# A change to a kernel

A Trainium2 kernel in raw Bass. Each change is traced through the code before it is run; then its result is given, and at the end why.

## The inputs

The reference program's inputs, by name, type and shape:

~~~text
x: float32 [2, 512, 512]
ctx_2048: float32 [2, 1024, 512]
mask_BxS2_bk0: bool [2, 1024]
mask_BxS2_ff1: float32 [2, 1024]
L0_attn_Wq: float32 [512, 512]
L0_attn_Wk: float32 [512, 512]
L0_attn_Wv: float32 [512, 512]
L0_attn_Wo: float32 [512, 512]
L0_ffn_gate_weight: float32 [16, 512]
L0_ffn_e_score_correction_bias: float32 [16]
L0_ffn_gate_proj: float32 [16, 352, 512]
L0_ffn_up_proj: float32 [16, 352, 512]
L0_ffn_down_proj: float32 [16, 512, 352]
L0_ffn_shared_gate_w: float32 [704, 512]
L0_ffn_shared_up_w: float32 [704, 512]
L0_ffn_shared_down_w: float32 [512, 704]
L1_attn_w_in: float32 [3072, 512]
L1_attn_w_out: float32 [512, 2048]
L1_attn_rms_w: float32 [512]
L1_xattn_Wq: float32 [512, 512]
L1_xattn_bq: float32 [512]
L1_xattn_Wk: float32 [512, 512]
L1_xattn_bk: float32 [512]
L1_xattn_Wv: float32 [512, 512]
L1_xattn_bv: float32 [512]
L1_xattn_Wqf: float32 [64, 32]
L1_xattn_Wkf: float32 [64, 32]
L1_xattn_Wo: float32 [512, 512]
L1_xattn_bo: float32 [512]
L1_ffn_w_shared1: float32 [512, 352]
L1_ffn_w_shared2: float32 [352, 512]
L1_ffn_w1: float32 [8, 512, 352]
L1_ffn_w2: float32 [8, 352, 512]
L1_ffn_w_router: float32 [512, 8]
~~~

## The kernel

This version passes the check below. Parts that the changes do not touch are left out, as marked.

~~~python
from contextlib import ExitStack
import concourse.bass as bass
from concourse import mybir
F32 = mybir.dt.float32
F32R = mybir.dt.float32r
BF16 = mybir.dt.bfloat16
U8 = mybir.dt.uint8
ALU = mybir.AluOpType
ACT = mybir.ActivationFunctionType
AX = mybir.AxisListType
P = 128
B, T, D = 2, 512, 512
NTOK = B * T
NT = NTOK // P
TT = T // P
KD = D // P
SC = 1024
CT = SC // P
INNER = 352
ITILES = [(0, 128), (128, 128), (256, 96)]
LN_EPS, RMS_EPS = 1e-5, 1e-6
MASKED = -1e30
SEM_START = 16384
class Mark:
    def __init__(self, sem, value, loop, back=0):
        self.sem, self.value, self.loop, self.back = sem, value, loop, back
class Loop:
    def __init__(self, n, start):
        self.n, self.start, self.per, self.index, self.over = n, start, {}, None, False
class Queue:
    ENGINES = ("pe", "act", "dve", "pool")
    def __init__(self, nc, sems):
        self.nc, self.sems = nc, sems
        self.engines = {"pe": nc.tensor, "act": nc.scalar, "dve": nc.vector, "pool": nc.gpsimd,
                        "sp": nc.sync}
        self.count = {s: 0 for s in sems}
        self.notes = {}
        self.loop_ = None
        self.dry = False
        self.seen = {e: {} for e in self.engines}
        for s in self.ENGINES:
            nc.sync.sem_inc(sems[s], SEM_START)
            self.count[s] = SEM_START
    def note(self, key, *marks):
        self.notes[key] = tuple(marks)
    def at(self, key):
        return self.notes.get(key, ())
    def _value(self, m):
        if m.loop is None:
            return m.value, None
        lp = m.loop
        if lp.over or m.back and lp is not self.loop_:
            return lp.start[m.sem] + (lp.n - 1) * lp.per.get(m.sem, 0) + m.value, None
        return lp.start[m.sem] + m.value - m.back * lp.per.get(m.sem, 0), lp
    def wait(self, eng, *marks):
        if self.dry:
            return
        most = {}
        for m in marks:
            v, lp = self._value(m)
            key = (m.sem, lp)
            most[key] = max(most.get(key, 0), v)
        for (s, lp), v in most.items():
            if self.seen[eng].get((s, lp), -1) >= v:
                continue
            self.seen[eng][(s, lp)] = v
            per = lp.per.get(s, 0) if lp else 0
            assert v > 0, (s, v)
            self.engines[eng].wait_ge(self.sems[s], lp.index * per + v if per else v)
            if per and eng in ("sp", "pool"):
                self.engines[eng].sem_inc(self.sems["passed"], 1)
    def op(self, eng, make, *waits, sem=None, by=1):
        sem = sem or eng
        if not self.dry:
            self.wait(eng, *waits)
            make(self.engines[eng]).then_inc(self.sems[sem], by)
        self.count[sem] += by
        base = self.loop_.start[sem] if self.loop_ else 0
        return Mark(sem, self.count[sem] - base, self.loop_)
    def quiet(self, eng, make, *waits):
        if not self.dry:
            self.wait(eng, *waits)
            make(self.engines[eng])
    def load(self, sem, make, *waits):
        return self.op("sp", make, *waits, sem=sem, by=16)
    def loop(self, n, body):
        lp = Loop(n, dict(self.count))
        before = dict(self.notes)
        self.loop_, self.dry = lp, True
        body(0)
        lp.per = {s: self.count[s] - lp.start[s] for s in self.count}
        ended = self.notes
        self.count = dict(lp.start)
        self.dry = False
        self.notes = dict(before)
        for k, marks in ended.items():
            back = tuple(Mark(m.sem, m.value, lp, 1) for m in marks if m.loop is lp)
            if back:
                self.notes[k] = before.get(k, ()) + back
        with self.nc.Fori(0, n) as i:
            lp.index = i
            body(i)
        assert all(self.count[s] - lp.start[s] == lp.per[s] for s in self.count)
        lp.over, self.loop_ = True, None
        self.count = {s: lp.start[s] + n * lp.per[s] for s in self.count}
        for seen in self.seen.values():
            for s, of in list(seen):
                if of is lp:
                    del seen[(s, of)]
    def fence(self):
        self.wait("sp", *[Mark(s, v, None) for s, v in self.count.items() if v and s != "fence"])
        told = self.op("sp", lambda e: e.nop(), sem="fence")
        for e in self.engines:
            if e != "sp":
                self.wait(e, told)
        self.notes = {}
def program(nc, t):
    ctx = ExitStack()
    with ctx:
        sems = {s: ctx.enter_context(nc.semaphore(f"s_{s}")) for s in
                ("pe", "act", "dve", "pool", "x", "small", "w", "w2", "ctx", "out", "turn0", "turn1", "fence", "passed")}
        q = Queue(nc, sems)
        bank = [ctx.enter_context(nc.psum_tensor(f"bank{i}", [P, 512], F32)) for i in range(8)]
        def sb(name, shape, dt=F32, scope=ctx):
            return scope.enter_context(nc.sbuf_tensor(name, [P] + list(shape), dt))
        X = sb("X", [NT, D])
        YH, YL = sb("YH", [KD, NTOK], F32R), sb("YL", [KD, NTOK], F32R)
# ... lines 128 to 140 left out
        m2 = q.op("pool", lambda e: e.affine_select(
            out=causal[:, :], in_=causal[:, :], compare_op=ALU.is_ge, fill=MASKED, base=0,
            pattern=[[-1, P]], channel_multiplier=1), zero2)
        m3 = q.op("dve", lambda e: e.tensor_copy(identb[:, :], ident[:, :]), m1)
        q.wait("pe", m1, m2, m3)
        attention(k, "a0", t["a0_qkv"], t["a0_wo"], heads=4, qtiles=1, hd=32)
        memory_attention(k, t["ctxT"], t["ctx"], t["mem_mask"])
# ... lines 148 to 154 left out
        end = q.load("out", lambda e: e.dma_start(
            t["out"].rearrange("b (t p) d -> p (b t) d", p=P), X[:, :, :]), *q.at("x"))
        q.wait("sp", end)
        q.fence()
def split(q, eng, hi, lo, src, *waits, scale=None, bias=None):
    hi32 = hi.bitcast(F32)
    if bias is not None:
        m = q.op("act", lambda e: e.activation(hi, src, ACT.Identity, bias=bias), *waits)
        return q.op(eng, lambda e: e.scalar_tensor_tensor(
            out=lo, in0=src, scalar=bias, in1=hi32, op0=ALU.add, op1=ALU.subtract), m)
    if scale is not None:
        m = q.op("act", lambda e: e.activation(hi, src, ACT.Copy, scale=scale), *waits)
        return q.op(eng, lambda e: e.scalar_tensor_tensor(
            out=lo, in0=src, scalar=scale, in1=hi32, op0=ALU.mult, op1=ALU.subtract), m)
    m = q.op("act", lambda e: e.activation(hi, src, ACT.Copy), *waits)
    return q.op(eng, lambda e: e.tensor_tensor(lo, src, hi32, ALU.subtract), m)
def splits(q, eng, parts, *waits, scale=1.0):
    for hi, _, src in parts:
        m = q.op("act", lambda e: e.activation(hi, src, ACT.Copy, scale=scale), *waits)
    for hi, lo, src in parts:
        last = q.op(eng, lambda e: e.scalar_tensor_tensor(
            out=lo, in0=src, scalar=scale, in1=hi.bitcast(F32), op0=ALU.mult, op1=ALU.subtract), m)
    return last
def product(q, out, lhs, rhs, *waits, first=True, last=True, check=True):
    n = len(lhs)
    m = None
    for i, ((lh, ll), (rh, rl)) in enumerate(zip(lhs, rhs)):
        for j, (a, b) in enumerate(((lh, rh), (lh, rl), (ll, rh))):
            make = lambda e: e.matmul(out, a, b, start=first and i == 0 and j == 0,
                                      stop=last and i == n - 1 and j == 2,
                                      skip_group_check=not check)
            if i == n - 1 and j == 2:
                m = q.op("pe", make, *waits)
            else:
                q.quiet("pe", make, *waits)
            waits = ()
    return m
class NormBuffers:
    def __init__(self, k, scope, name, n, y=None, rms=False):
        sb = lambda nm, shape: k["sb"](f"{name}_{nm}", shape, F32, scope)
        self.stats, self.moments, self.var = sb("stats", [n, 6]), sb("moments", [n, 2]), sb("var", [n])
        self.root, self.inv, self.u = sb("root", [n]), sb("inv", [n]), sb("u", [n])
        self.y = [sb(f"y{i}", [D])[:, :] for i in range(min(n, 4))] if y is None else y
        if rms:
            self.w, self.ln, self.shift = sb("w", [KD]), sb("ln", [n]), sb("shift", [n])
def inverse_root(q, f, *waits):
    v, r, u = f.var[:, :], f.inv[:, :], f.u[:, :]
    m = q.op("act", lambda e: e.activation(f.root[:, :], v, ACT.Sqrt), *waits)
    m = q.op("dve", lambda e: e.reciprocal(r, f.root[:, :]), m)
    m = q.op("dve", lambda e: e.tensor_tensor(u, r, r, ALU.mult), m)
    m = q.op("dve", lambda e: e.tensor_tensor(u, u, v, ALU.mult), m)
    m = q.op("dve", lambda e: e.tensor_scalar(u, u, -0.5, 1.5, ALU.mult, ALU.add), m)
    return q.op("dve", lambda e: e.tensor_tensor(r, r, u, ALU.mult), m)
def norm(k, f, n, x, yh, yl, rms=None):
    q, bank, ident = k["q"], k["bank"], k["ident"]
    def stats(of, *waits):
        ms = [q.op("dve", lambda e: e.bn_stats(f.stats[:, i, :], of(i)), *waits) for i in range(n)]
        even, odd = f.stats[:, :, 1:3], f.stats[:, :, 4:6]
        dif, mean, var = f.u[:, :], f.moments[:, :, 0], f.moments[:, :, 1]
        m = q.op("dve", lambda e: e.tensor_tensor(f.moments[:, :, :], even, odd, ALU.add), ms[-1])
        d = q.op("dve", lambda e: e.tensor_tensor(dif, even[:, :, 0], odd[:, :, 0], ALU.subtract))
        v = q.op("dve", lambda e: e.tensor_scalar(var, var, 1.0 / D, None, ALU.mult), m)
        d = q.op("dve", lambda e: e.tensor_tensor(dif, dif, dif, ALU.mult), d)
        q.op("dve", lambda e: e.tensor_scalar(mean, mean, 0.5, None, ALU.mult))
        return q.op("dve", lambda e: e.scalar_tensor_tensor(
            out=var, in0=dif, scalar=0.25, in1=var, op0=ALU.mult, op1=ALU.add), d, v)
# ... lines 221 to 224 left out
    if rms is not None:
# ... lines 226 to 234 left out
        shifted = q.op("dve", lambda e: e.tensor_scalar(f.ln[:, :], f.ln[:, :], 1.0, None, ALU.add), m, neg)
        q.wait("act", got)
        q.wait("dve", got)
    slots = len(f.y)
    ys = []
    def centre(i):
        ys.append(q.op("dve", lambda e: e.tensor_scalar(f.y[i % slots], x(i), f.moments[:, i, 0:1],
                                                        f.inv[:, i:i + 1], ALU.subtract, ALU.mult),
                       m_inv, *q.at(f"ny{i % slots} read")))
# ... lines 244 to 246 left out
    last = None
# ... lines 248 to 275 left out
def attention(k, name, w_qkv, w_out, heads, qtiles, hd, rotary=None, rms=None):
    q, bank, X, YH, YL = k["q"], k["bank"], k["X"], k["YH"], k["YL"]
# ... lines 278 to 283 left out
    raw = sb("raw", [KD, max(cols, 512)])
    WH, WL = sb("WH", [qtiles + 3, KD, P], F32R), sb("WL", [qtiles + 3, KD, P], F32R)
    o_tile = lambda r: qtiles + 2 if r == 0 else r - 1
    QH, QL = sb("QH", [qtiles, NTOK], F32R), sb("QL", [qtiles, NTOK], F32R)
    KH, KL = sb("KH", [heads, NTOK], F32R), sb("KL", [heads, NTOK], F32R)
    VH, VL = sb("VH", [heads, NT, P], F32R), sb("VL", [heads, NT, P], F32R)
    SLOTS = 3
    E = [sb(f"E{i}", [1280]) for i in range(SLOTS)]
    PHL = sb("PHL", [4, 1280], F32R)
    PH, PL = [PHL[:, i, :] for i in range(2)], [PHL[:, 2 + i, :] for i in range(2)]
# ... lines 294 to 307 left out
    ym = q.at("y")
# ... lines 309 to 315 left out
    SR, TR, OB = 4, 3, 7
# ... lines 317 to 320 left out
    def body(j):
# ... lines 322 to 357 left out
        def projected(c, b):
            nonlocal n
            bk, n = n % 8, n + 1
            a = slice(b * T, b * T + T)
            m = product(q, bank[bk][:, :], [w(c, kk) for kk in range(KD)], [y(kk, a) for kk in range(KD)],
                        ready[c], *ym, *q.at(f"bank{bk} read"))
            q.note(f"W{c} read", m)
            return bk, m
        def tile(c):
            for b in range(B):
                bk, m = projected(c, b)
                a = slice(b * T, b * T + T)
                if c < qtiles:
                    done[c, b] = split(q, "dve", QH[:, c, a], QL[:, c, a], bank[bk][:, :], m,
                                       *q.at(f"Q{c} read"), scale=scale)
                else:
                    done[c, b] = splits(q, "dve", [(KH[ps, h, a], KL[ps, h, a], bank[bk][ps, :])
                                                   for h, ps in head_rows], m, *q.at("K read"))
                q.note(f"bank{bk} read", done[c, b])
        def tile_to_rotate(c):
            f = E[slot(c)]
            for b in range(B):
                bk, m = projected(c, b)
                m = q.op("act", lambda e: e.activation(f[:, b * T:b * T + T], bank[bk][:, :], ACT.Copy), m,
                         *q.at(f"E{slot(c)} read"))
                q.note(f"bank{bk} read", m)
            for x in range(4):
                turned[c] = q.load(f"turn{slot(c)}", lambda e: e.dma_start(
                    swapped[slot(c)][32 * x:32 * x + 32, :], f[32 * (x ^ 1):32 * (x ^ 1) + 32, 0:NTOK]),
                    m, *q.at(f"swapped{slot(c)} read"))
        def value_tile():
            for b in range(B):
                bk, m = projected(qtiles + 1, b)
                evac[b] = q.op("act", lambda e: e.activation(E[1][:, b * T:b * T + T], bank[bk][:, :], ACT.Copy),
                               m, *q.at("E1 read"))
                q.note(f"bank{bk} read", evac[b])
# ... lines 394 to 422 left out
        taken, wo = 0, []
        def ring():
            nonlocal taken
            taken += 1
            return (taken - 1) % SR
        o = lambda x, r: x[:, o_tile(r), :, :].rearrange("p k n -> p (k n)")
        def output_weights(r):
            wo.append(split(q, "pool", o(WH, r), o(WL, r), raw[:, r, 0:D], wo_in,
                            *q.at(f"W{o_tile(r)} read")))
            q.note("raw read", *wo)
        def output(g):
            bk = ring()
            a = slice(g * P, g * P + P)
            m = product(q, bank[bk][:, :], [(QH[:, r, a], QL[:, r, a]) for r in range(qtiles)],
                        [(o(WH, r), o(WL, r)) for r in range(qtiles)], *wo,
                        *[OUT[r, g // TT] for r in range(qtiles)], *q.at(f"bank{bk} read"))
            add = q.op("dve", lambda e: e.tensor_tensor(X[:, g, :], bank[bk][:, :], X[:, g, :],
                                                        ALU.add), m, *q.at("x"))
            q.note(f"bank{bk} read", add)
            return m, add
        def scores(n):
            b, r, h = jobs[n]
            for ci, chunk in enumerate(chunks):
                bk = sbank[n, ci] = ring()
                for i, off in chunk:
# ... lines 448 to 450 left out
                    product(q, bank[bk][:, off:off + w_], [(QH[:, r, qs], QL[:, r, qs])],
                            [(KH[:, h, ks], KL[:, h, ks])], done[r, b], done[qtiles, b],
                            *q.at(f"bank{bk} read"), last=False)
                    S[n, ci] = q.op("pe", lambda e: e.matmul(
                        bank[bk][:, off + i * P:off + w_], identb[:, :], causal[:, :],
# ... lines 456 to 471 left out
        def normalise(n):
            sl = (n + 1) % SLOTS
            m = q.op("dve", lambda e: e.reciprocal(inv[:, sl, :], total[:, sl, :]), *EX[n],
                     *NRM.get((n - SLOTS, 3), ()), *q.at(f"inv{sl} read"))
            for i in range(TT):
                a = slice(e_at[i], e_at[i] + P * (i + 1))
                NRM[n, i] = (q.op("pool", lambda e: e.tensor_scalar(
                    E[sl][:, a], E[sl][:, a], inv[:, sl, i:i + 1], 0.0, ALU.mult, ALU.add), m),)
            q.note(f"inv{sl} read", *NRM[n, 3])
        def transposes(n):
            sl = (n + 1) % SLOTS
            for ci, chunk in enumerate(tchunks):
# ... lines 484 to 492 left out
                a = slice(at, at + size)
                TP[n, ci] = split(q, "dve", PH[n % 2][:, a], PL[n % 2][:, a], bank[bk][:, 0:size],
                                  m, *q.at(f"P{n % 2} read"))
                q.note(f"bank{bk} read", TP[n, ci])
            q.note(f"E{sl} read", m)
        def values(n):
            b, r, h = jobs[n]
            for ci, chunk in enumerate(tchunks):
                for sblk, _ in chunk:
# ... lines 502 to 504 left out
                    m = product(q, bank[OB][:, sblk * P:T], [v], [(PH[n % 2][:, a], PL[n % 2][:, a])],
                                TP[n, ci], done["v", b], *(q.at("bank7 read") if h == 0 else ()),
                                first=h == 0 and sblk == 0, last=h == heads - 1 and ci == 2)
            q.note(f"P{n % 2} read", m)
            if h == heads - 1:
                a = slice(b * T, b * T + T)
                OUT[r, b] = split(q, "dve", QH[:, r, a], QL[:, r, a], bank[OB][:, :], m)
                q.note("bank7 read", OUT[r, b])
        J = len(jobs)
# ... lines 514 to 541 left out
def memory_attention(k, ctxT, ctx_rows, mask):
    q, bank, X, YH, YL = k["q"], k["bank"], k["X"], k["YH"], k["YL"]
# ... lines 544 to 549 left out
    CH, CL = sb("CH", [KD, SC], F32R), sb("CL", [KD, SC], F32R)
    RH, RL = sb("RH", [CT, D], F32R), sb("RL", [CT, D], F32R)
# ... lines 552 to 554 left out
    E = [sb(f"E{i}", [SC]) for i in range(2)]
    PH, PL = [sb(f"PH{i}", [SC], F32R) for i in range(2)], [sb(f"PL{i}", [SC], F32R) for i in range(2)]
    top, total = sb("top", [NT, 2]), sb("total", [NT, 2])
    nb, inv = sb("nb", [NT]), sb("inv", [NT])
    m_in = [q.load("small", lambda e: e.dma_start(
        ma[:, b, :], mask[b].rearrange("(a n) -> a n", a=1).broadcast_to([P, SC]))) for b in range(B)][-1]
    z = q.op("pool", lambda e: e.memset(ones[:, :], 0.0))
    z = q.op("pool", lambda e: e.memset(ones[0:1, :], 1.0), z)
    mm, vm, cm, rm = {}, {}, {}, {}
    def load_context(b):
        cl = [q.load(sem, lambda e: e.dma_start(craw[:, a, :], ctxT[b, :, a, :]), *q.at("craw read"))
              for sem, a in (("ctx", slice(0, 2)), ("w", slice(2, 4)))]
        rl = q.load("w2", lambda e: e.dma_start(rraw[:, :, :], ctx_rows[b]), *q.at("rraw read"))
        return cl, rl
    def masks(b):
        m = q.op("pool", lambda e: e.tensor_copy(mf[:, :], ma[:, b, :]), m_in, *q.at("mf read"))
        mm[b] = q.op("pool", lambda e: e.tensor_scalar(mb[:, b, :], mf[:, :], -MASKED, MASKED, ALU.mult,
                                                       ALU.add), m)
        return m
    def valid_(b, m):
        vm[b] = q.op("dve", lambda e: e.tensor_reduce(valid[:, b:b + 1], mf[:, :], AX.X, ALU.max), m)
        q.note("mf read", vm[b])
    def split_context(b, cl, engines):
        ms = []
        for kk in range(KD):
            ms.append(split(q, engines[kk], CH[:, kk, :], CL[:, kk, :], craw[:, kk, :], cl[kk // 2],
                            *q.at("C read")))
        q.note("craw read", *ms)
        cm[b] = ms
    def split_rows(b, rl):
        ms = [split(q, ("pool", "dve")[c % 2], RH[:, c, :], RL[:, c, :], rraw[:, c, :], rl, *q.at("R read"))
              for c in range(CT)]
        q.note("rraw read", *ms[-2:])
        rm[b] = ms[-2:]
    cl, rl = load_context(0)
    kept = masks(0)
    f = NormBuffers(k, s, "m_n", NT)
    split_context(0, cl, ["pool"] * KD)
    norm(k, f, NT, lambda i: X[:, i, :], YH, YL)
    ym = q.at("y")
    valid_(0, kept)
    EX, TP, IM = {}, {}, {}
    def scores(i):
        b = i // TT
        for h in range(2):
            bk = (2 * i + h) % 4
            a = slice(h * 512, h * 512 + 512)
            ts = slice(i * P, i * P + P)
            product(q, bank[bk][:, :], [(YH[:, kk, ts], YL[:, kk, ts]) for kk in range(KD)],
                    [(CH[:, kk, a], CL[:, kk, a]) for kk in range(KD)], *cm[b], *ym,
                    *q.at(f"bank{bk} read"), last=False)
            sm = q.op("pe", lambda e: e.matmul(bank[bk][:, :], ones[:, :], mb[:, b, a], start=False,
                                               stop=True), mm[b], z)
# ... lines 608 to 621 left out
    def transposes(i):
        for h in range(2):
# ... lines 624 to 629 left out
            a = slice(h * 512, h * 512 + 512)
            TP[i] = split(q, "dve", PH[i % 2][:, a], PL[i % 2][:, a], bank[bk][:, :], m,
                          *q.at(f"mP{i % 2} read"))
            q.note(f"bank{bk} read", TP[i])
# ... lines 634 to 672 left out
    s.close()
def router_ranks(q, sb, name, v, shape, top, *waits):
    n = shape[-1]
    before, ge = sb(f"{name}_before", shape), [sb(f"{name}_ge{i}", shape) for i in range(2)]
    m = q.op("dve", lambda e: e.memset(before[:, :, :], 0.0), *waits)
    yield
    for d in range(1, n):
        g = ge[d % 2][:, :, 0:n - d]
        m1 = q.op("dve", lambda e: e.tensor_tensor(g, v[:, :, 0:n - d], v[:, :, d:n], ALU.is_ge), m)
        yield
        m2 = q.op("dve", lambda e: e.tensor_tensor(before[:, :, d:n], before[:, :, d:n], g, ALU.subtract), m1)
        yield
        m = q.op("dve", lambda e: e.scalar_tensor_tensor(
            out=before[:, :, 0:n - d], in0=g, scalar=1.0, in1=before[:, :, 0:n - d], op0=ALU.subtract,
            op1=ALU.add), m2)
        yield
    m = q.op("dve", lambda e: e.tensor_scalar(before[:, :, :], before[:, :, :], 0.5 - top, None,
                                              ALU.is_ge), m)
    yield
    return before, m
def experts(k, name, w_up, w_down, routed, shared, gated, router, bias):
    q, bank, X, YH, YL = k["q"], k["bank"], k["X"], k["YH"], k["YL"]
    s = ExitStack()
    sb = lambda nm, shape, dt=F32: k["sb"](f"{name}_{nm}", shape, dt, s)
    E_ = routed + shared
    cols = INNER * (2 if gated else 1)
    raw, UH, UL = sb("raw", [KD, cols]), sb("UH", [KD, cols], F32R), sb("UL", [KD, cols], F32R)
    draw = sb("draw", [3, D])
    DH, DL = sb("DH", [3, D], F32R), sb("DL", [3, D], F32R)
    HH, HL = sb("HH", [3, NTOK], F32R), sb("HL", [3, NTOK], F32R)
# ... lines 703 to 705 left out
    f = NormBuffers(k, s, f"{name}_n", NT, [x[:, :] for x in act + hid])
    def weights(e_):
        up_in = q.load("w", lambda e: e.dma_start(raw[:, :, :], w_up[e_]), *q.at("raw read"))
        q.load("w2", lambda e: e.dma_start(
            draw[:, 0:2, :], w_down[e_, 0:256, :].rearrange("(k p) n -> p k n", p=P)), *q.at("draw read"))
        dn_in = q.load("w2", lambda e: e.dma_start(draw[0:96, 2, :], w_down[e_, 256:INNER, :]))
        if isinstance(e_, int):
            um = [split(q, ("dve", "pool")[kk % 2], UH[:, kk, :], UL[:, kk, :], raw[:, kk, :], up_in)
                  for kk in range(KD)]
        else:
            um = [split(q, "pool", UH[:, :, :], UL[:, :, :], raw[:, :, :], up_in, *q.at("U read"))]
        q.note("raw read", *um)
        split(q, "pool", DH[:, 0:2, :], DL[:, 0:2, :], draw[:, 0:2, :], dn_in, *q.at("D read"))
        dm = split(q, "pool", DH[0:96, 2, :], DL[0:96, 2, :], draw[0:96, 2, :], dn_in)
        q.note("draw read", dm)
        return um, dm
    norm(k, f, NT, lambda i: X[:, i, :], YH, YL)
    ym = q.at("y")
    for x in ("act0", "act1", "hid0", "hid1"):
        q.note(f"{x} read", *ym)
    q.wait("pe", *ym)
    routing = route(k, sb, name, router, bias, routed, shared, comb)
    def body(e_, aside=lambda: None):
        um, dm = weights(e_)
        first = isinstance(e_, int)
        if not first:
            cm = q.op("dve", lambda e: e.tensor_scalar(
                cw[:, :], comb[:, :, bass.ds(e_ - 1, 1)].rearrange("p t a -> p (t a)"), 1.0, None, ALU.mult),
                *q.at("x"))
        H = {}
        n = 0
        for b in range(B):
            ts = slice(b * T, b * T + T)
            y = [(YH[:, kk, ts], YL[:, kk, ts]) for kk in range(KD)]
            for it, (r0, rows) in enumerate(ITILES):
                gb, ub = (2 * n) % 4, (2 * n + 1) % 4
                sl = n % 2
                n += 1
                wt = lambda c: [(UH[:, kk, c:c + rows], UL[:, kk, c:c + rows]) for kk in range(KD)]
                gm = product(q, bank[gb][0:rows, :], wt(r0), y, *um, *q.at(f"bank{gb} read"))
                if gated:
                    pm = product(q, bank[ub][0:rows, :], wt(INNER + r0), y, *q.at(f"bank{ub} read"))
                else:
                    pm = gm
                am = q.op("act", lambda e: e.activation(act[sl][0:rows, :], bank[gb][0:rows, :],
                                                        ACT.Silu), gm, *q.at(f"act{sl} read"))
                q.note(f"bank{gb} read", am)
                src = act
                if gated:
                    am = q.op("dve", lambda e: e.tensor_tensor(
                        hid[sl][0:rows, :], bank[ub][0:rows, :], act[sl][0:rows, :], ALU.mult),
                        am, pm, *q.at(f"hid{sl} read"))
                    q.note(f"bank{ub} read", am)
                    q.note(f"act{sl} read", am)
                    src = hid
                H[it, b] = split(q, "dve", HH[0:rows, it, ts], HL[0:rows, it, ts],
                                 src[sl][0:rows, :], am, *q.at(f"H{b} read"))
                q.note(f"{'hid' if gated else 'act'}{sl} read", H[it, b])
                aside()
        q.note("U read", pm)
        for g in range(NT):
# ... lines 767 to 774 left out
            else:
                add = q.op("dve", lambda e: e.scalar_tensor_tensor(
                    out=X[:, g, :], in0=bank[bk][:, :], scalar=cw[:, g:g + 1], in1=X[:, g, :],
                    op0=ALU.mult, op1=ALU.add), m, cm)
            aside()
            q.note(f"bank{bk} read", add)
# ... lines 781 to 790 left out
def route(k, sb, name, router, bias, routed, shared, comb):
    q, bank, YH, YL = k["q"], k["bank"], k["YH"], k["YL"]
    R = routed
    raw = sb("rw", [KD, R])
    RH, RL = sb("rh", [KD, R], F32R), sb("rl", [KD, R], F32R)
    lt = sb("lt", [NTOK])
    sc = sb("sc", [NT, R])
    den = sb("den", [NT])
    got = q.load("small", lambda e: e.dma_start(raw[:, :, :], router.rearrange("(k p) n -> p k n", p=P)))
    m = split(q, "dve", RH[:, :, :], RL[:, :, :], raw[:, :, :], got)
    for b in range(B):
        a = slice(b * T, b * T + T)
        lm = product(q, bank[4 + b][0:R, :], [(RH[:, kk, :], RL[:, kk, :]) for kk in range(KD)],
                     [(YH[:, kk, a], YL[:, kk, a]) for kk in range(KD)], m)
        m2 = q.op("act", lambda e: e.activation(lt[0:R, a], bank[4 + b][0:R, :], ACT.Copy), lm)
        q.note(f"bank{4 + b} read", m2)
    yield
    for g in range(NT):
        m = q.op("pe", lambda e: e.transpose(bank[6][:, g * R:(g + 1) * R], lt[0:R, g * P:(g + 1) * P],
                                             k["ident"][0:R, 0:R]), m2)
    logits = sb("lg", [NT, R])[:, :, :]
    m = q.op("dve", lambda e: e.tensor_copy(logits, bank[6][:, 0:NT * R].rearrange("p (t r) -> p t r", r=R)), m)
    q.note("bank6 read", m)
    yield
    if bias is not None:
        G, TOPG, TOPK, FACTOR = 4, 2, 6, 2.5
        S_ = R // G
        bs, ch = sb("bs", [R]), sb("ch", [NT, R])
        pair, gs, gt = sb("pair", [NT * G, 6]), sb("gs", [NT, G]), sb("gt", [NT * G, S_])
        bm = q.load("turn0", lambda e: e.dma_start(
            bs[:, :], bias.rearrange("(a n) -> a n", a=1).broadcast_to([P, R])))
        sm = q.op("act", lambda e: e.activation(sc[:, :, :], logits, ACT.Sigmoid), m)
# ... lines 823 to 827 left out
        at = 0
# ... lines 829 to 844 left out
    else:
        TOPK, FACTOR = 2, 1.0
# ... lines 847 to 865 left out
        m = q.op("dve", lambda e: e.tensor_scalar(den[:, :], den[:, :], 1e-20, None, ALU.add), m)
        yield
    m = q.op("dve", lambda e: e.reciprocal(den[:, :], den[:, :]), m)
    yield
    if FACTOR != 1.0:
        m = q.op("dve", lambda e: e.tensor_scalar(den[:, :], den[:, :], FACTOR, None, ALU.mult), m)
        yield
    m = q.op("dve", lambda e: e.tensor_tensor(
        comb[:, :, shared - 1:shared - 1 + R], sc[:, :, :],
        den[:, :].rearrange("p (t a) -> p t a", a=1).broadcast_to([P, NT, R]), ALU.mult), m)
    yield
    if shared > 1:
        q.op("dve", lambda e: e.memset(comb[:, :, 0:shared - 1], 1.0))
def linear_attention(k, t):
    q, bank, X, YH, YL = k["q"], k["bank"], k["X"], k["YH"], k["YL"]
    ident = k["ident"]
    HN, HD, FD = 16, 32, 64
    G = P // HD
    VA = HD + 1
    NP_ = HN // 2
    s = ExitStack()
    sb = lambda nm, shape, dt=F32: k["sb"](f"lin_{nm}", shape, dt, s)
    raw = sb("raw", [KD, D])
    W1, W2 = ((sb(f"W{i}H", [KD, D], F32R), sb(f"W{i}L", [KD, D], F32R)) for i in (1, 2))
    W = {"k": W1, "v": W2, "q": W1, "o": W2}
    FR = [sb(f"FR{i}", [G * FD]) for i in range(2)]
    F = {w: (sb(f"F{w}H", [G * FD], F32R), sb(f"F{w}L", [G * FD], F32R)) for w in "qk"}
    bq, bk, bv, bo = sb("bq", [KD]), sb("bk", [KD]), sb("bv", [D]), sb("bo", [D])
    am = sb("am", [CT])
    craw = sb("craw", [KD, 512])
    CH, CL = sb("CH", [KD, SC], F32R), sb("CL", [KD, SC], F32R)
    KH, KL = sb("KH", [KD, T], F32R), sb("KL", [KD, T], F32R)
    kf = sb("kf", [HN * FD])
    kfH, kfL = ([sb(f"kf{x}{i}", [HN * FD], F32R) for i in range(2)] for x in "HL")
    v = sb("v", [HN, VA])
    vHL = [sb(f"vHL{i}", [2, HN, VA], F32R) for i in range(2)]
    acc, zero = sb("acc", [B * NP_, 2, 2 * VA]), sb("zero", [D])
    zerob = sb("zerob", [3 * 4 * VA], BF16)
    pairs = {5: (0, 1, 2), 6: (3, 4, 5), 7: (6, 7)}
    kvH, kvL = sb("kvH", [B * NP_, 2 * VA], F32R), sb("kvL", [B * NP_, 2 * VA], F32R)
    qfH, qfL = (c[:, :, :].rearrange("p k (a t) -> p (k a) t", t=T) for c in (CH, CL))
    den = sb("den", [2, HN])
    o = [kf[:, i * D:(i + 1) * D] for i in range(2)]
    oH, oL = ([x[0][:, i * D:(i + 1) * D].rearrange("p (c t) -> p c t", c=KD) for i in range(2)] for x in (kfH, kfL))
    f = NormBuffers(k, s, "lin_n", NT, [kf[:, i * D:(i + 1) * D] for i in range(2)] + [bo[:, :], zero[:, :]])
    def weights(x, eng, *free):
        m = q.load("w", lambda e: e.dma_start(
            raw[:, :, :], t[f"l_{x}"].rearrange("(k p) n -> p k n", p=P)), *q.at("raw read"))
        for kk in range(KD):
            m2 = split(q, eng, W[x][0][:, kk, :], W[x][1][:, kk, :], raw[:, kk, :], m, *free)
        q.note("raw read", m2)
        return m2
    w = lambda x, kk, a: (W[x][0][:, kk, a], W[x][1][:, kk, a])
    q.load("small", lambda e: e.dma_start(bq[:, :], t["l_bq"]))
    q.load("small", lambda e: e.dma_start(bk[:, :], t["l_bk"]))
    everywhere = lambda to, of, *waits: q.load("small", lambda e: e.dma_start(
        to[:, :], t[of].rearrange("(a n) -> a n", a=1).broadcast_to([P, D])), *waits)
    small = everywhere(bv, "l_bv")
    fr = {}
    for i, x in enumerate("kq"):
        m = q.op("pool", lambda e: e.memset(FR[i][:, :], 0.0))
        for g in range(G):
            fr[x] = q.load(("w2", "turn0")[i], lambda e: e.dma_start(
                FR[i][g * HD:(g + 1) * HD, g * FD:(g + 1) * FD], t[f"l_{x}f"]), m)
    q.op("pool", lambda e: e.memset(v[:, :, HD:VA], 1.0))
    z = q.op("pool", lambda e: e.memset(zerob[:, :], 0.0))
    for kv in (kvH, kvL):
        kvz = q.op("pool", lambda e: e.memset(kv[:, :, :].bitcast(F32), 0.0))
    for i, x in enumerate("kq"):
        fs = split(q, "pool", F[x][0][:, :], F[x][1][:, :], FR[i][:, :], fr[x])
    for e_ in ("act", "dve", "pe", "pool"):
        q.wait(e_, small, z, kvz, fs)
    wk = weights("k", "pool")
    norm(k, f, NT, lambda i: X[:, i, :], YH, YL)
    q.note("kf read", *q.at("y"))
    bo_in = everywhere(bo, "l_bo", *q.at("y"))
    z = q.op("pool", lambda e: e.memset(zero[:, :], 0.0), *q.at("y"))
    q.wait("dve", bo_in, z)
    wv = weights("v", "dve")
    def keys_values(b):
        small = q.load("small", lambda e: e.dma_start(am[:, :], t["l_mask"][b]), *q.at("am read"))
        vm, fm, km = {}, {}, {}
        def context(h):
            hs = slice(h * 512, h * 512 + 512)
            m = q.load("ctx", lambda e: e.dma_start(craw[:, :, :], t["ctxT"][b, :, :, hs]), *q.at("craw read"))
            ms = []
            for kk in range(KD):
                cm = split(q, ("dve", "pool")[kk % 2], CH[:, kk, hs], CL[:, kk, hs], craw[:, kk, :], m, *q.at(f"C{h} read"))
                ms.append(cm)
            q.note("craw read", *ms[-2:])
            return ms[-2:]
        def keys(h):
            hs = slice(h * 512, h * 512 + 512)
            for c in range(KD):
                m = product(q, bank[c][:, :], [w("k", kk, slice(c * P, c * P + P)) for kk in range(KD)],
                            [(CH[:, kk, hs], CL[:, kk, hs]) for kk in range(KD)], wk, *cm[h],
                            *q.at(f"bank{c} read"))
                km[c] = split(q, "dve", KH[:, c, :], KL[:, c, :], bank[c][:, :], m, *q.at("K read"),
                              bias=bk[:, c:c + 1])
                q.note(f"bank{c} read", km[c])
        def values_and_features(i):
            a = slice(i * P, i * P + P)
            ka = slice(i % 4 * P, i % 4 * P + P)
            r = 4
            m = product(q, bank[r][:, :], [(CH[:, kk, a], CL[:, kk, a]) for kk in range(KD)],
                        [w("v", kk, slice(0, D)) for kk in range(KD)], wv, *cm[i // 4], *q.at(f"bank{r} read"))
            if i % 4 == 3:
                q.note(f"C{i // 4} read", m)
            added = q.op("dve", lambda e: e.tensor_tensor(
                v[:, :, 0:HD], bank[r][:, :].rearrange("p (h e) -> p h e", e=HD),
                bv[:, :].rearrange("p (h e) -> p h e", e=HD), ALU.add), m, *q.at("v read"))
            q.note(f"bank{r} read", added)
            kfm = []
            for c in range(2):
                r = (2 * i + c) % 4
                for d in range(2):
                    m = product(q, bank[r][:, d * 256:(d + 1) * 256],
                                [(KH[:, 2 * c + d, ka], KL[:, 2 * c + d, ka])],
                                [(F["k"][0][:, :], F["k"][1][:, :])], km[2 * c + d], *q.at(f"bank{r} read"))
                fs = slice(c * 512, c * 512 + 512)
                kfm.append(q.op("dve", lambda e: e.tensor_scalar(
                    kf[:, fs], bank[r][:, :], 0.0, am[:, i:i + 1], ALU.max, ALU.mult), m, small,
                    *q.at("kf read")))
                q.note(f"bank{r} read", kfm[-1])
            q.note("K read", m)
            vm[i] = split(q, "dve", vHL[i % 2][:, 0, :, :], vHL[i % 2][:, 1, :, :], v[:, :, :], added,
                          *q.at(f"kv{i % 2} read"))
            q.note("v read", vm[i])
            for c in range(2):
                fs = slice(c * 512, c * 512 + 512)
                fm[i] = split(q, "dve", kfH[i % 2][:, fs], kfL[i % 2][:, fs], kf[:, fs], kfm[c],
                              *q.at(f"kv{i % 2} read"))
            q.note("kf read", fm[i])
        def contract(i):
            for r, ps in pairs.items():
                n = len(ps) * 4 * VA
                nothing = lambda e, at: e.matmul(bank[r][:, 0:n], k["identb"][:, :], zerob[:, 0:n],
                                                 start=at == "start", stop=at == "stop")
                if i == 0:
                    q.quiet("pe", lambda e: nothing(e, "start"), *q.at(f"bank{r} read"))
                for d, p_ in enumerate(ps):
                    fs = slice(p_ * P, p_ * P + P)
                    at = d * 4 * VA
                    both = vHL[i % 2][:, :, 2 * p_:2 * p_ + 2, :].rearrange("p x h e -> p x (h e)")
                    q.quiet("pe", lambda e: e.matmul(
                        bank[r][:, at:at + 4 * VA], kfH[i % 2][:, fs], both, start=False, stop=False,
                        skip_group_check=True), fm[i], vm[i])
                    m = q.op("pe", lambda e: e.matmul(
                        bank[r][:, at:at + 2 * VA], kfL[i % 2][:, fs], both[:, 0, :], start=False, stop=False,
                        skip_group_check=True))
                if i == CT - 1:
                    m = q.op("pe", lambda e: nothing(e, "stop"))
                    m2 = q.op("dve", lambda e: e.tensor_tensor(
                        acc[:, bass.ds(b * NP_ + ps[0], len(ps)), :, :].rearrange("p a x e -> p (a x e)"),
                        bank[r][:, 0:n], zero[:, 0:n], ALU.add), m)
                    q.note(f"bank{r} read", m2)
                    q.note("acc", m2)
            q.note(f"kv{i % 2} read", m)
        cm = {0: context(0)}
        for i in range(CT):
            if i == 2:
                cm[1] = context(1)
            if i % 4 == 0:
                keys(i // 4)
            values_and_features(i)
            if i >= 1:
                contract(i - 1)
        contract(CT - 1)
        q.note("am read", *q.at("kf read"))
    q.loop(B, keys_values)
    last = q.at("K read") + q.at("kv0 read") + q.at("kv1 read")
    wq = weights("q", "dve", *last)
    both = q.op("dve", lambda e: e.tensor_tensor(acc[:, :, 0, :], acc[:, :, 0, :], acc[:, :, 1, :], ALU.add),
                *q.at("acc"))
    for h in range(2):
        ps, es = slice(h * FD, (h + 1) * FD), slice(h * VA, (h + 1) * VA)
        kvm = split(q, "dve", kvH[ps, :, es], kvL[ps, :, es], acc[ps, :, 0, es], both)
    wo = weights("o", "pool", *last)
    ym = q.at("y")
    for e_ in ("act", "dve", "pe"):
        q.wait(e_, *last)
    def queries(b):
        QH, QL = KH, KL
        qm, pm, num, tr = {}, {}, {}, {}
        def query(c):
            r = c % 2
            m = product(q, bank[r][:, :], [w("q", kk, slice(c * P, c * P + P)) for kk in range(KD)],
                        [(YH[:, kk, bass.ds(b * T, T)], YL[:, kk, bass.ds(b * T, T)]) for kk in range(KD)],
                        wq, *ym, *q.at(f"bank{r} read"))
            qm[c] = split(q, "dve", QH[:, c, :], QL[:, c, :], bank[r][:, :], m, *q.at("Q read"),
                          bias=bq[:, c:c + 1])
            q.note(f"bank{r} read", qm[c])
        def features(c):
            for d in range(2):
                p_ = 2 * c + d
                r = 2 + p_ % 2
                m = product(q, bank[r][:, :], [(F["q"][0][:, d * P:(d + 1) * P], F["q"][1][:, d * P:(d + 1) * P])],
                            [(QH[:, c, :], QL[:, c, :])], qm[c], *q.at(f"bank{r} read"))
                hi = q.op("act", lambda e: e.activation(qfH[:, p_, :], bank[r][:, :], ACT.Relu), m,
                          *q.at("qf read"))
                pm[p_] = q.op("dve", lambda e: e.scalar_tensor_tensor(
                    out=qfL[:, p_, :], in0=bank[r][:, :], scalar=0.0, in1=qfH[:, p_, :].bitcast(F32),
                    op0=ALU.max, op1=ALU.subtract), hi)
                q.note(f"bank{r} read", pm[p_])
            if c == KD - 1:
                q.note("Q read", m)
        def readout(i):
            a = slice(i * P, i * P + P)
            for c in range(2):
                r = (4, 5, 6, 7)[(2 * i + c) % 4]
                for d in range(4):
                    p_ = 4 * c + d
                    m = product(q, bank[r][:, d * 2 * VA:(d + 1) * 2 * VA], [(qfH[:, p_, a], qfL[:, p_, a])],
                                [tuple(x[:, bass.ds(b * NP_ + p_, 1), :].rearrange("p a e -> p (a e)")
                                       for x in (kvH, kvL))], pm[p_], kvm, *q.at(f"bank{r} read"))
                hs = slice(8 * c, 8 * c + 8)
                nu = bank[r][:, 0:8 * VA].rearrange("p (h e) -> p h e", e=VA)
                dh = den[:, i % 2, hs]
                m1 = q.op("dve", lambda e: e.tensor_scalar(dh, nu[:, :, HD], 1e-8, None, ALU.add), m)
                m1 = q.op("dve", lambda e: e.reciprocal(dh, dh), m1)
                num[i] = q.op("dve", lambda e: e.tensor_tensor(
                    o[i % 2][:, 8 * c * HD:8 * (c + 1) * HD].rearrange("p (h e) -> p h e", e=HD), nu[:, :, 0:HD],
                    dh.rearrange("p (h a) -> p h a", a=1).broadcast_to([P, 8, HD]), ALU.mult), m1,
                    *q.at(f"o{i % 2} read"))
                q.note(f"bank{r} read", num[i])
            if i == TT - 1:
                q.note("qf read", m)
        def transposed(i):
            r = i % 2
            for c in range(KD):
                m = q.op("pe", lambda e: e.transpose(bank[r][:, c * P:(c + 1) * P], o[i % 2][:, c * P:(c + 1) * P],
                                                     ident[:, :]), num[i], *q.at(f"bank{r} read"))
            q.note(f"o{i % 2} read", m)
            tr[i] = split(q, "dve", oH[i % 2], oL[i % 2], bank[r][:, :].rearrange("p (c t) -> p c t", c=KD), m,
                          *q.at(f"oH{i % 2} read"))
            q.note(f"bank{r} read", tr[i])
        def project(i):
            r = 2 + i % 2
            m = product(q, bank[r][:, :], [(oH[i % 2][:, c, :], oL[i % 2][:, c, :]) for c in range(KD)],
                        [w("o", c, slice(0, D)) for c in range(KD)], tr[i], wo, *q.at(f"bank{r} read"))
            q.note(f"oH{i % 2} read", m)
            xs = X[:, bass.ds(b * TT + i, 1), :].rearrange("p a d -> p (a d)")
            x1 = q.op("dve", lambda e: e.tensor_tensor(xs, bank[r][:, :], xs, ALU.add), m)
            q.note(f"bank{r} read", x1)
            q.note("x", q.op("dve", lambda e: e.tensor_tensor(xs, xs, bo[:, :], ALU.add), x1))
        for c in range(KD + 1):
            if c < KD:
                query(c)
            if c >= 1:
                features(c - 1)
        for i in range(TT + 2):
            if i < TT:
                readout(i)
            if 1 <= i <= TT:
                transposed(i - 1)
            if i >= 2:
                project(i - 2)
    q.loop(B, queries)
    q.fence()
    s.close()
_OUT = [((B, T, D), "float32")]
def _laid_out(i):
    import numpy as np
    c = np.ascontiguousarray
    def by_rows(w):
        return w.reshape(KD, P, -1).transpose(1, 0, 2)
    def qkv(wq, wk, wv):
        return c(np.stack([np.concatenate([by_rows(x) for x in parts], axis=2) for parts in zip(wq, wk, wv)]))
    a = {}
    a["x"] = i["x"]
    ctx = i["ctx_2048"]
    a["ctxT"] = c(ctx.transpose(0, 2, 1).reshape(B, KD, P, SC).transpose(0, 2, 1, 3))
    a["ctx"] = c(ctx.reshape(B, CT, P, D).transpose(0, 2, 1, 3))
    a["mem_mask"] = i["mask_BxS2_bk0"]
    cut = [slice(j * P, j * P + P) for j in range(4)]
    q, kk, v, o = (i[f"L0_attn_W{x}"].T for x in "qkvo")
    a["a0_qkv"] = qkv([q[:, s] for s in cut], [kk[:, s] for s in cut], [v[:, s] for s in cut])
    a["a0_wo"] = c(np.stack([o[s][:, None] for s in cut]))
    w = i["L1_attn_w_in"].T
    q = w[:, :2048].reshape(D, 4, 2, 4, 64).transpose(1, 0, 3, 2, 4).reshape(4, D, 512)
    kk, v = w[:, 2048:2560], w[:, 2560:]
    a["a1_qkv"] = qkv(list(q), [kk[:, s] for s in cut], [v[:, s] for s in cut])
    o = i["L1_attn_w_out"].T.reshape(4, 2, 4, 64, D).transpose(0, 1, 3, 2, 4)
    a["a1_wo"] = c(o.reshape(4, P, 4, D))
    a["rms_w"] = i["L1_attn_rms_w"].reshape(KD, P).T
# ... lines 1151 to 1153 left out
    a["rotary"] = np.stack([np.tile(co, (4, 1)), np.concatenate([-si, si, -si, si])], axis=1)
# ... lines 1155 to 1172 left out
    for x in "qk":
        a[f"l_b{x}"] = a[f"l_b{x}"].reshape(KD, P).T
    a["l_mask"] = i["mask_BxS2_ff1"].reshape(B, CT, P).transpose(0, 2, 1)
    return {n: c(x) for n, x in a.items()}
def kernel(**inputs):
    import numpy as np
    import concourse.bacc as bacc
    from concourse.bass_utils import run_bass_kernel_spmd
    nc = bacc.Bacc("TRN2", target_bir_lowering=False, num_devices=1)
    arrays = _laid_out({n: np.asarray(x) for n, x in inputs.items()})
    t = {n: nc.dram_tensor(n, x.shape, mybir.dt.from_np(x.dtype), kind="ExternalInput").ap()
         for n, x in arrays.items()}
    t["out"] = nc.dram_tensor("out", _OUT[0][0], F32, kind="ExternalOutput").ap()
    program(nc, t)
    r = run_bass_kernel_spmd(nc, [arrays], core_ids=[0])
    return r.results[0]["out"]
~~~

## The check

Each version is built for the chip and then run in the instruction-level simulator with its race detector on. The run must end, and the outputs must be finite and agree with the reference within bounds. A version can fail by a data race, a semaphore race, a deadlock, NaN or inf, wrong values, a read of memory that it has not written, or a refusal by the build. The simulator fills memory that was never written with NaN and refuses most reads of bytes that still belong to an earlier tile. The race detector takes semaphore waits and drains, with what follows from them, as order. Queue order serves between TensorE's matmuls and transposes, except in the row-tile case below; on another engine it does not order a compute instruction's write after an earlier compute instruction's read, whatever the distance. It also counts as data races, when nothing orders them, two engines on one PSUM bank and 32-partition quadrant, reads included; two matmuls from different row tiles of one tiling mode into one bank and quadrant; and two Pool instructions in which different Q7 cores both read or both write the same 16 partitions, the cores being counted from each operand's start partition. A wait on an engine's compute instruction covers its earlier compute instructions. Most reads of SBUF or PSUM bytes last written under another tensor's name are refused, padding included.

## Change 1, to the kernel above

~~~diff
--- before.py
+++ after.py
@@ -908,14 +908,16 @@
     o = [kf[:, i * D:(i + 1) * D] for i in range(2)]
     oH, oL = ([x[0][:, i * D:(i + 1) * D].rearrange("p (c t) -> p c t", c=KD) for i in range(2)] for x in (kfH, kfL))
     f = NormBuffers(k, s, "lin_n", NT, [kf[:, i * D:(i + 1) * D] for i in range(2)] + [bo[:, :], zero[:, :]])
-    def weights(x, eng, *free):
-        m = q.load("w", lambda e: e.dma_start(
+    def load_weights(x):
+        return q.load("w", lambda e: e.dma_start(
             raw[:, :, :], t[f"l_{x}"].rearrange("(k p) n -> p k n", p=P)), *q.at("raw read"))
-        for kk in range(KD):
-            m2 = split(q, eng, W[x][0][:, kk, :], W[x][1][:, kk, :], raw[:, kk, :], m, *free)
-        q.note("raw read", m2)
-        return m2
+    def split_weights(x, loaded, *free):
+        ms = [split(q, ("dve", "pool")[kk % 2], W[x][0][:, kk, :], W[x][1][:, kk, :], raw[:, kk, :], loaded, *free)
+              for kk in range(KD)]
+        q.note("raw read", *ms[-2:])
+        return ms[-2:]
     w = lambda x, kk, a: (W[x][0][:, kk, a], W[x][1][:, kk, a])
+    wk_in = load_weights("k")
     q.load("small", lambda e: e.dma_start(bq[:, :], t["l_bq"]))
     q.load("small", lambda e: e.dma_start(bk[:, :], t["l_bk"]))
     everywhere = lambda to, of, *waits: q.load("small", lambda e: e.dma_start(
@@ -935,15 +937,14 @@
         fs = split(q, "pool", F[x][0][:, :], F[x][1][:, :], FR[i][:, :], fr[x])
     for e_ in ("act", "dve", "pe", "pool"):
         q.wait(e_, small, z, kvz, fs)
-    wk = weights("k", "pool")
+    wk = split_weights("k", wk_in)
+    wv_in = load_weights("v")
     norm(k, f, NT, lambda i: X[:, i, :], YH, YL)
     q.note("kf read", *q.at("y"))
-    bo_in = everywhere(bo, "l_bo", *q.at("y"))
     z = q.op("pool", lambda e: e.memset(zero[:, :], 0.0), *q.at("y"))
-    q.wait("dve", bo_in, z)
-    wv = weights("v", "dve")
+    q.wait("dve", z)
+    wv = split_weights("v", wv_in)
     def keys_values(b):
-        small = q.load("small", lambda e: e.dma_start(am[:, :], t["l_mask"][b]), *q.at("am read"))
         vm, fm, km = {}, {}, {}
         def context(h):
             hs = slice(h * 512, h * 512 + 512)
@@ -958,19 +959,21 @@
             hs = slice(h * 512, h * 512 + 512)
             for c in range(KD):
                 m = product(q, bank[c][:, :], [w("k", kk, slice(c * P, c * P + P)) for kk in range(KD)],
-                            [(CH[:, kk, hs], CL[:, kk, hs]) for kk in range(KD)], wk, *cm[h],
+                            [(CH[:, kk, hs], CL[:, kk, hs]) for kk in range(KD)], *wk, *cm[h],
                             *q.at(f"bank{c} read"))
                 km[c] = split(q, "dve", KH[:, c, :], KL[:, c, :], bank[c][:, :], m, *q.at("K read"),
                               bias=bk[:, c:c + 1])
                 q.note(f"bank{c} read", km[c])
+            q.note("W1 read", m)
         def values_and_features(i):
             a = slice(i * P, i * P + P)
             ka = slice(i % 4 * P, i % 4 * P + P)
             r = 4
             m = product(q, bank[r][:, :], [(CH[:, kk, a], CL[:, kk, a]) for kk in range(KD)],
-                        [w("v", kk, slice(0, D)) for kk in range(KD)], wv, *cm[i // 4], *q.at(f"bank{r} read"))
+                        [w("v", kk, slice(0, D)) for kk in range(KD)], *wv, *cm[i // 4], *q.at(f"bank{r} read"))
             if i % 4 == 3:
                 q.note(f"C{i // 4} read", m)
+            q.note("W2 read", m)
             added = q.op("dve", lambda e: e.tensor_tensor(
                 v[:, :, 0:HD], bank[r][:, :].rearrange("p (h e) -> p h e", e=HD),
                 bv[:, :].rearrange("p (h e) -> p h e", e=HD), ALU.add), m, *q.at("v read"))
@@ -1022,6 +1025,7 @@
                     q.note("acc", m2)
             q.note(f"kv{i % 2} read", m)
         cm = {0: context(0)}
+        small = q.load("small", lambda e: e.dma_start(am[:, :], t["l_mask"][b]), *q.at("am read"))
         for i in range(CT):
             if i == 2:
                 cm[1] = context(1)
@@ -1033,17 +1037,19 @@
         contract(CT - 1)
         q.note("am read", *q.at("kf read"))
     q.loop(B, keys_values)
+    bo_in = everywhere(bo, "l_bo", *q.at("y"))
+    wq = split_weights("q", load_weights("q"), *q.at("W1 read"))
+    wo = split_weights("o", load_weights("o"), *q.at("W2 read"))
     last = q.at("K read") + q.at("kv0 read") + q.at("kv1 read")
-    wq = weights("q", "dve", *last)
     both = q.op("dve", lambda e: e.tensor_tensor(acc[:, :, 0, :], acc[:, :, 0, :], acc[:, :, 1, :], ALU.add),
                 *q.at("acc"))
     for h in range(2):
         ps, es = slice(h * FD, (h + 1) * FD), slice(h * VA, (h + 1) * VA)
         kvm = split(q, "dve", kvH[ps, :, es], kvL[ps, :, es], acc[ps, :, 0, es], both)
-    wo = weights("o", "pool", *last)
     ym = q.at("y")
     for e_ in ("act", "dve", "pe"):
         q.wait(e_, *last)
+    q.wait("dve", bo_in)
     def queries(b):
         QH, QL = KH, KL
         qm, pm, num, tr = {}, {}, {}, {}
@@ -1051,7 +1057,7 @@
             r = c % 2
             m = product(q, bank[r][:, :], [w("q", kk, slice(c * P, c * P + P)) for kk in range(KD)],
                         [(YH[:, kk, bass.ds(b * T, T)], YL[:, kk, bass.ds(b * T, T)]) for kk in range(KD)],
-                        wq, *ym, *q.at(f"bank{r} read"))
+                        *wq, *ym, *q.at(f"bank{r} read"))
             qm[c] = split(q, "dve", QH[:, c, :], QL[:, c, :], bank[r][:, :], m, *q.at("Q read"),
                           bias=bq[:, c:c + 1])
             q.note(f"bank{r} read", qm[c])
@@ -1102,7 +1108,7 @@
         def project(i):
             r = 2 + i % 2
             m = product(q, bank[r][:, :], [(oH[i % 2][:, c, :], oL[i % 2][:, c, :]) for c in range(KD)],
-                        [w("o", c, slice(0, D)) for c in range(KD)], tr[i], wo, *q.at(f"bank{r} read"))
+                        [w("o", c, slice(0, D)) for c in range(KD)], tr[i], *wo, *q.at(f"bank{r} read"))
             q.note(f"oH{i % 2} read", m)
             xs = X[:, bass.ds(b * TT + i, 1), :].rearrange("p a d -> p (a d)")
             x1 = q.op("dve", lambda e: e.tensor_tensor(xs, bank[r][:, :], xs, ALU.add), m)
~~~

### Trace

1. The hunks, in order.
   - `weights` splits into `load_weights` (SP, semaphore `w`, buffer `raw`) and `split_weights` (act, then dve/pool alternating, returning two marks). `wk_in` is issued first.
   - The `v` load moves ahead of `norm`. `bo_in` and its DVE wait leave this place. The `am` load leaves the top of the loop body.
   - `*wk` and `*wv` are spread, and notes `W1 read` and `W2 read` are added.
   - The `am` load (semaphore `small`) now follows `context(0)`.
   - After the loop: `bo_in` (semaphore `small`), then the `q` and `o` loads and splits, freed by W1/W2 notes. A DVE wait on `bo_in` is added.
   - `*wq` and `*wo` are spread.

2. `raw` and `w`. Does the `v` load overwrite `raw` while it is being read? It waits `q.at("raw read")`, which is `ms[-2:]`: kk=2 on dve and kk=3 on pool. Those marks cover kk=0 and kk=1 on the same engines, and each lo operation waited on its act operation, so the act reads are covered too. Every act read also waited on `loaded`, so the previous 16 counts on `w` were consumed before the next load. The same chain holds for v to q and q to o. Both `raw` and `w` are ordered.

3. W1 reuse. `split_weights("q", ..., *q.at("W1 read"))` writes W1 after the loop. The note is set at the end of `keys(h)`. Since the loop is over, its mark evaluates to start + 1*per + value, the last product of `keys(1)` in b=1. Act waits for it, and the dve/pool lo write waits for act, so the order reaches both halves. W2's note is last set at i=7, b=1, which is the last reader of the `v` weights. Attention used the key `W1 read` as well, but here the assignment inside the body sets it anew. No overwrite is left open here.

4. Dropping `*last` from the q split. Do the K, C or kf buffers lose protection? The split touches only `raw` and W1. `for e_ in ("act", "dve", "pe"): q.wait(e_, *last)` still stands before `queries`, so the rewrite of CH/CL as qfH/qfL and of `kf` as `o` stays behind the PE readers. `kvm` writes kvH/kvL, which the `keys_values` loop does not read.

5. `bo` bytes. `bo` is slot 2 of the norm's y buffers. The new load waits `q.at("y")`, the end of norm, so the slot is free. `project` reads `bo` on DVE after `q.wait("dve", bo_in)`. `zero` keeps its own memset and wait. The data in `bo` is safe.

6. `am` bytes. Trip 1's load waits the back marks of `am read`, which equal `kf read`, the DVE mark `fm[7]` of trip 0. Every reader of `am` is a DVE `tensor_scalar` before it. Placing the load after `context(0)` only delays it, and `context(0)` needs nothing from `am`, so no cycle forms.

7. Counts on `small`, before the loop. Let S be the count once `bv` has landed. All four compute engines wait for S. In the loop per["small"] is 16. DVE waits S+16 in trip 0 and S+32 in trip 1, at `kfm.append(... m, small, ...)`. For trip 0, the `am` load waits DVE >= start + value - per. After `fm[7]` only the three DVE adds of `contract(7)` follow, so value = per - 3 and the threshold is start - 3. In the old code four DVE splits of `v` followed the DVE wait on `bo_in`, so this threshold put `am` behind that wait. In the new code no `bo_in` is outstanding there and DVE waited S long before. Trip 0 is ordered. Trip 1's load waits `fm[7]` of trip 0, issued on DVE after its S+16 wait, so that pair is ordered too.

8. Counts on `small`, at the loop exit. What holds `bo_in` until DVE has passed the S+32 wait? SP's stream in trip 1 is: `ctx` load for h=0; `am` load (S+16 to S+32); `ctx` load for h=1, which waits `craw read`; then, outside the loop, `bo_in` (S+32 to S+48) with only `*q.at("y")`. The `y` marks predate the loop.
   `craw read` at that point is the dve and pool splits of `context(0)`. On DVE these precede `values_and_features(0)`, where the S+32 wait sits. They say nothing about `am` having landed or the wait having been met.

9. Could another line close the gap? `am read` is noted at the end of trip 1, but the `everywhere(bo, ...)` call does not take it. The `q` load's `raw read` comes after `bo_in` and names pre-loop marks. `fence` follows only after `queries`. The printed `loop` adds no wait of its own at exit. `SP` carries on as soon as the h=1 load is issued.

10. The machine's view. The trip 1 `am` load and `bo_in` can both be in flight on `small`. The Trainium skill's DMA page says a DMA's completion count is made of increments from engines that finish independently, and that two DMAs in flight on one semaphore let a wait pass before the earlier has fully landed. Here DVE's S+32 can be met by 15 counts of `am` plus one of `bo_in`. Issue order on SP gives no completion order, so part of `am` could still be stale when `kf` is formed.

11. Remaining places. `*wq`, `*wo`, `*wk` and `*wv` pass both dve and pool marks to PE. The pool splits use SBUF operands only. No buffer is added, so space does not grow. Lines between the layers are left out, so what precedes the early `wk_in` load cannot be read; the old `bq` and FR loads started at about the same point.

12. Weighing. The fault is `bo_in` on `small` after the loop, unordered with DVE's second-trip wait for `am`. It follows from the order graph, whatever the timing. Stale `am` data would be a consequence of the same gap and needs an unlucky landing, so it ranks below. The forecast is a refusal for a semaphore race on `small`. The main doubt is a barrier at the end of `Fori` that the printed code does not show.

Verdict before the run: it fails with a semaphore race (chance of passing: 11 in 100).

### Result

The version failed with a semaphore race.

~~~text
SemaphoreRace: DVE (I-7461) waits for semaphore $105 s_small >= 160, which can be met by SP (I-7320) (incremented it to 160) and also by SP (I-8344) (incremented it to 176): on hardware the wait may pass after either.
~~~

## Trying a fix

Step 8 found it: I-7461 is DVE's second-trip wait for `am`, S+32 = 160 with S = 128. I-7320 is that `am` load, and I-8344 is `bo_in`, reaching 176. `bo_in` must wait for `am read`; moving it below the weight loads leaves them unblocked.

~~~diff
--- before.py
+++ after.py
@@ -1038,7 +1038,7 @@
         q.note("am read", *q.at("kf read"))
     q.loop(B, keys_values)
-    bo_in = everywhere(bo, "l_bo", *q.at("y"))
     wq = split_weights("q", load_weights("q"), *q.at("W1 read"))
     wo = split_weights("o", load_weights("o"), *q.at("W2 read"))
+    bo_in = everywhere(bo, "l_bo", *q.at("y"), *q.at("am read"))
     last = q.at("K read") + q.at("kv0 read") + q.at("kv1 read")
     both = q.op("dve", lambda e: e.tensor_tensor(acc[:, :, 0, :], acc[:, :, 0, :], acc[:, :, 1, :], ALU.add),
~~~

After the loop `am read` resolves to the second trip's `fm[7]` on DVE, which follows the wait for 160, so the increment to 176 comes after it. SP's new wait needs no later load, so no cycle forms. Counts and space stay unchanged. The remaining risk is a second fault hidden by this one, perhaps at the early `wk_in` load, whose predecessors are left out. Chance of passing: 86 in 100.

The patched version passed the check.

The pass shows that ordering `bo_in` after DVE's wait removes the race; the patched version was not run on a chip. `am read` is not the only mark that can serve: ordering `bo_in` after the full increments of the second-trip `am` load would meet the rule too. The patch cures the fault. The move alone seems enough, since the `o` load waits for DVE splits after `fm[7]`; neither half was run alone. `bo_in` can no longer overlap the end of the second trip. The wait alone at the old line would also hold back the `q` load.

## Why change 1 failed

The check's rule decides: on a semaphore that only DMA loads raise, an increment that a wait does not count must be ordered after the wait, or after the increments that it counted. `bo_in` was ordered after neither.

Before the change, `q.wait("dve", bo_in, z)` preceded the four DVE splits of `v`, and the first `am` load waited for the first of them. On a chip, step 10's mixed counts could let DVE read part of a stale `am`.

The trace in hindsight. The forecast of the trace was right. Step 8 decided it and holds. Step 4 is wrong on one reader: in the loop `kf` is read by ACT and DVE, while PE reads `kfH` and `kfL`. Its conclusion stands, because `last` contains the end of `contract(7)`, which waited for `fm[7]` and so for those reads. The failing run settles the doubt about a barrier at the end of `Fori`: the checker found no order there. Step 11 could not read what precedes `wk_in`; the patched version keeps that early load and passed, so the check raised no objection to it.

To carry over. When a DMA load is moved among loads that use the same semaphore, check for each wait that does not count it that the load is ordered after that wait, or after the increments that the wait counts; readiness of the destination buffer is not enough.
